# A change to a kernel

A Trainium2 kernel in raw Bass. Each change is traced through the code before it is run; then its result is given, and at the end why.

## The inputs

From the reference program:

~~~python
kernel_name = 'mk_conv_preact_d2_conv_nhwc256_f8c1e7'
~~~

The reference program's inputs, by name, type and shape:

~~~text
x: float32 [1, 128, 256, 256]
L0_conv_ln_w: float32 [128, 256, 256]
L0_conv_ln_b: float32 [128, 256, 256]
L0_conv_wq: float32 [256, 128]
L0_conv_wk: float32 [256, 128]
L0_conv_wv: float32 [256, 128]
L0_conv_wb: float32 [4, 128]
L0_conv_wg_w: float32 [256, 128]
L0_conv_wg_b: float32 [256]
L0_conv_wrep_w: float32 [128, 256]
L0_conv_wrep_b: float32 [128]
L1_conv_nonbatched_bias: float32 [1, 8, 256, 256]
L1_conv_Wq: float32 [256, 256]
L1_conv_Wk: float32 [256, 256]
L1_conv_Wv: float32 [256, 256]
L1_conv_Wg: float32 [256, 256]
L1_conv_gating_bias: float32 [256]
L1_conv_Wo: float32 [256, 256]
L1_conv_bo: float32 [256]
~~~

## The kernel

This version passes the check below. Parts that the changes do not touch are left out, as marked.

~~~python
from contextlib import ExitStack
import concourse.bass as bass
from concourse import mybir
ALU = mybir.AluOpType
ACT = mybir.ActivationFunctionType
AX = mybir.AxisListType
F32 = mybir.dt.float32
F16 = mybir.dt.float16
P = 128
BANK = 512
BIG = 3.0e38
GROUPS = 32
EPS_NORM = 1e-5
def wait(eng, sem, value):
    if isinstance(value, int) and value <= 0:
        return
    eng.wait_ge(sem, value)
def each_row(eng, rows, blk, row):
    n = rows // blk
    row(-1, blk - 1, False, False, True)
    for k in range(blk):
        row(0, k, k > 0, True, True)
    with eng.Fori(1, n - 1) as b:
        for k in range(blk):
            row(b, k, True, True, True)
    for k in range(blk):
        row(n - 1, k, True, True, k < blk - 1)
    row(n, 0, True, False, False)
BY_DVE = {4: (), 8: (4, 5, 6)}
def copied(eng, S, r, h, nh):
    mine = [n for n in range(nh) if (n in BY_DVE[nh]) == (h in BY_DVE[nh])]
    wait(eng, S["ptv" if h in BY_DVE[nh] else "pt"], r * len(mine) + mine.index(h) + 1)
def two_layers(nc, x, ln_w, ln_b, wq0, wk0, wv0, wg0, wb0, wg0_b, wrep, wrep_b,
               pair_bias1, wq1, wk1, wv1, wg1, wg1_b, wo1, bo1, ident, out):
    C, H, W = x.shape
    JT = W // P
    NH0 = wb0.shape[1]
    D0 = wq0.shape[1] // NH0
    NH1 = pair_bias1.shape[0]
    D1 = wq1.shape[1] // NH1
    D = W
    MT = wq0.shape[1] // P
    GS = W // GROUPS
    COUNT = float(C * H * GS)
    SCALE0 = float(D0) ** -0.5
    SCALE1 = float(D1) ** -0.5
    QR = 4
    CH = QR * W
    NCH = H // QR
    PR = 2
    PW = PR * W
    NP = H // PR
    NR1 = C
    BW = 32
    with ExitStack() as ctx:
        def sb(name, shape, dt=F32):
            return ctx.enter_context(nc.sbuf_tensor(name, shape, dt))
        def sem(name):
            return ctx.enter_context(nc.semaphore(name))
        ps = ctx.enter_context(nc.psum_tensor("ps", [P, 8, BANK], F32))
        psS = [ps[:, b, :].rearrange("p (t k) -> p t k", t=JT) for b in (0, 1)]
        psT = [ps[:, b, :].rearrange("p (t j) -> p t j", t=JT) for b in (2, 3)]
        psJ = [ps[:, b, :].rearrange("p (t j) -> p t j", t=2) for b in (4, 5, 6)]
        psO = ps[:, 7, :].rearrange("p (m j) -> p m j", m=2)
        psA = [ps[0:3 * BW, b:b + 2, :] for b in (0, 2)]
        ident_sb = sb("ident_sb", [P, P])
        ones = sb("ones", [P, P])
        wq0_sb, wk0_sb, wv0_sb, wg0_sb = (sb(n, [P, MT * P]) for n in ("wq0_sb", "wk0_sb", "wv0_sb", "wg0_sb"))
        wb0_sb = sb("wb0_sb", [P, BW])
        gb0 = sb("gb0", [P, MT])
        gb1 = sb("gb1", [P, MT])
        rb0 = sb("rb0", [P, 1])
        split0 = {n: sb(f"{n}0_parts", [P, 2, MT * P], F16) for n in "qkvg"}
        split1 = {n: sb(f"{n}1_parts", [P, 2, MT, D], F16) for n in "qkvg"}
        wrep_sb = sb("wrep_sb", [P, MT, C])
        wo1_parts = sb("wo1_parts", [P, 2, MT, D], F16)
        bo1_sb = sb("bo1_sb", [P, JT, D])
        nbias0 = sb("nbias0", [P, NH0, JT, W])
# ... lines 79 to 83 left out
        bias_parts = nc.dram_tensor("bias_parts", [3, NH0, H, W], F32, kind="Internal").ap()
        gsum = sb("gsum", [P, 2, GROUPS])
        gtot = sb("gtot", [P, 2, GROUPS])
        st = sb("st", [P, 8, GROUPS])
        tall = sb("tall", [P, 4])
        mean_r, rstd_r = sb("mean_r", [P, PR, W]), sb("rstd_r", [P, PR, W])
        parts_sb = abuf[:].rearrange("p a n (m t k) -> p a (n m) t k", t=JT, k=W)
        x_in, w_in, b_in, xln, xres, x1 = (
            sb(n, [P, 2, PW]) for n in ("x_in", "w_in", "b_in", "xln", "xres", "x1"))
        wq1_sb, wk1_sb, wv1_sb, wg1_sb = (buf[:, n].rearrange("p (t d) -> p t d", t=MT)
                                          for buf in (w_in, b_in) for n in range(2))
        wo1_sb = xln[:, 1].rearrange("p (t d) -> p t d", t=MT)
        sqr = sb("sqr", [P, PW])
        sum1 = sb("sum1", [P, 2, PW])
        xparts = sb("xparts", [P, 2, 2, PW], F16)
        qk_sb = sb("qk_sb", [P, 4, MT, W], F16)
        HH0, HH1 = P // D0, P // D1
        stacked = sb("stacked", [P, 2, HH1, 2, MT, W], F16)
        stacked1 = stacked[:]
        stacked0 = stacked1.rearrange("p b h s m w -> p b (h s) m w")[:, :, 0:3 * HH0].rearrange(
            "p b (h s) m w -> p b h s m w", s=3)
        th_sb = sb("th_sb", [P, 2, MT, W])
        v_sb = sb("v_sb", [P, 2, JT, MT * P])
        p_sb = sb("p_sb", [P, 4, JT, W])
        pT_sb = sb("pT_sb", [P, NH1, JT, W])
# ... lines 109 to 113 left out
        og_sb = sb("og_sb", [P, MT, W])
        og_parts = sb("og_parts", [P, 2, MT, W], F16)
        late = [pT_sb[:].rearrange("p (a n h) t k -> p a n (h t k)", a=2, n=2)[:, a] for a in range(2)]
        late.append(p_sb[:].rearrange("p (n h) t k -> p n (h t k)", n=2))
        xa, wa, ba = ([abuf[:, a, 0], abuf[:, a, 1], late[a][:, 0], late[a][:, 1]] for a in range(3))
        r_in, xn, r_b, y_sb = (buf[:, n].rearrange("p (b t d) -> p b t d", b=2, t=JT)
                               for buf in (ya, sq) for n in range(2))
        xnT = sb("xnT", [P, 2, MT, W], F16)
        x1_dram = nc.dram_tensor("x1_dram", [C, H, W], F32, kind="Internal").ap()
        sp_seen = sem("sp_seen")
        wb0_in = sem("wb0_in")
        weights_in = sem("weights_in")
        consts_set = sem("consts_set")
        setup_done = sem("setup_done")
        split_step = sem("split_step")
        a_loaded = [sem(f"a_loaded{k}") for k in range(4)]
        a_prod, a_sum, a_sq = sem("a_prod"), sem("a_sum"), sem("a_sq")
        a_mm, a_out = sem("a_mm"), sem("a_out")
        a_stored = [sem("a_stored0"), sem("a_stored1")]
        st_step, st_red, st_mm = sem("st_step"), sem("st_red"), sem("st_mm")
        st_var, st_sqrt = sem("st_var"), sem("st_sqrt")
        parts_in, bias_ready = sem("parts_in"), sem("bias_ready")
        stats_ready = [sem("stats_ready0"), sem("stats_ready1")]
        def layer_sems(n):
            names = ("s", "t", "av", "q", "k", "v", "g", "r", "out", "max", "exp", "qh", "qe", "kh", "ke", "ve", "ge",
                     "pt", "ptv", "den", "wide", "gr", "gate", "oh", "oe", "fin", "xh", "st", "nstep", "ln", "sstep", "res", "xt", "xte", "seen")
            return {k: sem(f"l{n}_{k}") for k in names}
        S0, S1 = layer_sems(0), layer_sems(1)
        l1_stacked = [sem(f"l1_stacked{hh}") for hh in range(P // D1)]
        c_loaded = [sem("c_loaded0"), sem("c_loaded1")]
        c_stored = [sem("c_stored0"), sem("c_stored1")]
        e_loaded = [sem("e_loaded0"), sem("e_loaded1")]
        e_stored = [sem("e_stored0"), sem("e_stored1")]
        def by_pair(a):
            return a.rearrange("c (p r) j -> p c (r j)", r=PR)
        def by_chunk(a):
            return a.rearrange("c (n r) j -> n c (r j)", r=QR)
        x_c, w_c, b_c = by_chunk(x), by_chunk(ln_w), by_chunk(ln_b)
# ... lines 152 to 155 left out
        weight_loads = [
            (ident_sb[:], ident), (wq0_sb[:], wq0), (wk0_sb[:], wk0), (wv0_sb[:], wv0), (wg0_sb[:], wg0),
            (wrep_sb[:], wrep.rearrange("(t p) o -> p t o", p=P)),
            (gb0[:], wg0_b), (gb1[:], wg1_b), (rb0[:], wrep_b),
# ... lines 160 to 167 left out
        WEIGHTS = 16 * len(weight_loads)
        CONSTS = 3
        SETUP_OPS = 4
        block = ctx.enter_context(nc.Block())
        @block.sync
        def _(sp):
            sp.wait_ge(consts_set, 1)
            sp.dma_start(wb0_sb[:, 0:NH0], wb0).then_inc(wb0_in, 16)
            def load_chunk(n, k):
                wait(sp, a_mm, n - 3)
                sp.sem_inc(sp_seen, 1)
                wait(sp, a_sum, n * 2 - 4)
                sp.dma_start(xa[k], x_c[n]).then_inc(a_loaded[k], 16)
                sp.dma_start(wa[k], w_c[n]).then_inc(a_loaded[k], 16)
                sp.dma_start(ba[k], b_c[n]).then_inc(a_loaded[k], 16)
            def store_products(n, par):
                wait(sp, a_out, n + 1)
                for a in range(3):
                    sp.dma_start(parts_c[n, a], prod[a * BW:a * BW + NH0, par]).then_inc(a_stored[par], 16)
# ... lines 187 to 213 left out
            def load_pair(p, par):
                wait(sp, S0["res"], p - 1)
                sp.dma_start(x_in[:, par], x_p[p]).then_inc(c_loaded[par], 16)
                sp.dma_start(w_in[:, par], w_p[p]).then_inc(c_loaded[par], 16)
                sp.dma_start(b_in[:, par], b_p[p]).then_inc(c_loaded[par], 16)
            def store_pair(p, par):
                wait(sp, S0["fin"], p * 2 + 2)
                sp.dma_start(x1_p[p], x1[:, par]).then_inc(c_stored[par], 16)
            def row0(b, k, prv, cur, nxt):
                r = b * 4 + k
                if cur and k % 2 == 0 and not (isinstance(b, int) and b * 2 + k // 2 + 2 >= NP):
                    load_pair(b * 2 + k // 2 + 2, k // 2)
                if nxt:
                    par = (k + 1) % 2
                    sp.wait_ge(S0["qe"], r + 2)
                    for hh in range(HH0):
                        for a in range(2):
                            sp.dma_start(stacked0[a * D0:(a + 1) * D0, par, hh, 0],
                                         qk_sb[hh * D0:(hh + 1) * D0, a]).then_inc(S0["st"], 16)
                    sp.wait_ge(S0["ke"], r + 2)
                    for hh in range(HH0):
                        for a in range(2):
                            sp.dma_start(stacked0[a * D0:(a + 1) * D0, par, hh, 1:3],
                                         qk_sb[hh * D0:(hh + 1) * D0, 2:4]).then_inc(S0["st"], 16)
                if prv and cur and k % 2 == 1 and not (isinstance(b, int) and b * 2 + k // 2 < 1):
                    store_pair(b * 2 + k // 2 - 1, (k // 2 + 1) % 2)
            sp.wait_ge(setup_done, SETUP_OPS)
            load_pair(0, 0)
            load_pair(1, 1)
            each_row(sp, H, 4, row0)
            store_pair(NP - 1, 1)
            for par in range(2):
                sp.wait_ge(c_stored[par], 16 * (NP // 2))
            def load_row(r, par):
                wait(sp, S1["res"], r - 1)
                sp.dma_start(r_in[:, par], x1_l[r]).then_inc(e_loaded[par], 16)
            def store_row(r, par):
                wait(sp, S1["fin"], r + 1)
                sp.dma_start(out_l[r], y_sb[:, par]).then_inc(e_stored[par], 16)
            def row1(b, k, prv, cur, nxt):
# ... lines 254 to 256 left out
                if cur and not (isinstance(r, int) and r + 2 >= NR1):
                    load_row(r + 2, k)
                if nxt:
                    par = (k + 1) % 2
                    sp.wait_ge(S1["ke"], r + 2)
                    for hh in range(HH1):
                        for n in range(HH1):
                            q, k_ = n // 2, 2 + n % 2
                            sp.dma_start(stacked1[n * D1:(n + 1) * D1, par, hh],
                                         qk_sb[hh * D1:(hh + 1) * D1, q:k_ + 1:k_ - q]
                                         ).then_inc(l1_stacked[hh], 16)
            load_row(0, 0)
            load_row(1, 1)
            each_row(sp, NR1, 2, row1)
            store_row(NR1 - 1, 1)
            for par in range(2):
                sp.wait_ge(e_stored[par], 16 * (NR1 // 2))
        @block.gpsimd
        def _(pool):
            nc.gpsimd.memset(wb0_sb[:], 0.0).then_inc(consts_set, 1)
# ... lines 277 to 281 left out
            nc.gpsimd.tensor_scalar(gb1[:], gb1[:], 0.5, 0.0, ALU.mult, ALU.add).then_inc(setup_done, 1)
            nc.gpsimd.tensor_scalar(wv0_sb[:], wv0_sb[:], 0.5, 0.0, ALU.mult, ALU.add).then_inc(split_step, 1)
            nc.gpsimd.tensor_scalar(wv1_sb[:], wv1_sb[:], 0.5, 0.0, ALU.mult, ALU.add).then_inc(split_step, 1)
            pool.wait_ge(split_step, 2)
            whole = [(wq0_sb, split0["q"]), (wk0_sb, split0["k"]), (wv0_sb, split0["v"]), (wg0_sb, split0["g"]),
                     (wq1_sb, split1["q"]), (wk1_sb, split1["k"]), (wv1_sb, split1["v"]), (wg1_sb, split1["g"]),
                     (wo1_sb, wo1_parts)]
# ... lines 289 to 295 left out
            def norm_pair(i, par):
                p = i * 2 + par
                pool.wait_ge(c_loaded[par], i * 48 + 48)
                wait(pool, S0["v"], p * 2 - 2)
                nc.gpsimd.tensor_tensor(xln[:, par], x_in[:, par], mean, ALU.subtract).then_inc(S0["nstep"], 1)
                pool.wait_ge(S0["nstep"], p * 5 + 1)
                nc.gpsimd.tensor_tensor(xln[:, par], xln[:, par], rstd, ALU.mult).then_inc(S0["nstep"], 1)
                pool.wait_ge(S0["nstep"], p * 5 + 2)
                nc.gpsimd.tensor_tensor(xln[:, par], xln[:, par], w_in[:, par], ALU.mult).then_inc(S0["nstep"], 1)
                pool.wait_ge(S0["nstep"], p * 5 + 3)
                nc.gpsimd.tensor_tensor(xln[:, par], xln[:, par], b_in[:, par], ALU.add).then_inc(S0["nstep"], 1)
                pool.wait_ge(S0["nstep"], p * 5 + 4)
                pool.sem_inc(S0["seen"], 1)
                nc.gpsimd.tensor_scalar(xparts[:, par, 0], xln[:, par], 1.0, 0.0, ALU.mult, ALU.add
                                        ).then_inc(S0["nstep"], 1)
                pool.wait_ge(S0["nstep"], p * 5 + 5)
                nc.gpsimd.tensor_tensor(xparts[:, par, 1], xln[:, par], xparts[:, par, 0], ALU.subtract
                                        ).then_inc(S0["ln"], 1)
            def sum_pair(i, par):
                p = i * 2 + par
                wait(pool, S0["fin"], p * 2 + 2)
                wait(pool, S0["sstep"], p * 3)
                nc.gpsimd.tensor_tensor(sqr[:], x1[:, par], x1[:, par], ALU.mult).then_inc(S0["sstep"], 1)
                nc.gpsimd.tensor_tensor(sum1[:, 0], sum1[:, 0], x1[:, par], ALU.add).then_inc(S0["sstep"], 1)
                pool.wait_ge(S0["sstep"], p * 3 + 1)
                nc.gpsimd.tensor_tensor(sum1[:, 1], sum1[:, 1], sqr[:], ALU.add).then_inc(S0["sstep"], 1)
            def residual_pair(i, par):
                p = i * 2 + par
                wait(pool, S0["fin"], p * 2 - 2)
                pool.sem_inc(S0["seen"], 1)
                nc.gpsimd.tensor_scalar(xres[:, par], x_in[:, par], 1.0, rb0[:, 0:1], ALU.mult, ALU.add
                                        ).then_inc(S0["res"], 1)
            pool.wait_ge(stats_ready[0], 1)
            for par in range(2):
# ... lines 330 to 340 left out
            def norm_row(i, par):
                r = i * 2 + par
                pool.wait_ge(e_loaded[par], i * 16 + 16)
                wait(pool, S1["xt"], r - 1)
                nc.gpsimd.tensor_tensor(xn[:, par], r_in[:, par], mean1, ALU.subtract).then_inc(S1["nstep"], 1)
                pool.wait_ge(S1["nstep"], r + 1)
                nc.gpsimd.tensor_tensor(xn[:, par], xn[:, par], rstd1, ALU.mult).then_inc(S1["ln"], 1)
            def residual_row(r, par):
                wait(pool, S1["fin"], r - 1)
                nc.gpsimd.tensor_tensor(r_b[:, par], r_in[:, par], bo1_sb[:], ALU.add).then_inc(S1["res"], 1)
            def split_outputs(r):
                wait(pool, S1["gate"], r + 1)
                pool.sem_inc(S1["seen"], 1)
                nc.gpsimd.tensor_scalar(og_parts[:, 0], og_sb[:], 1.0, 0.0, ALU.mult, ALU.add).then_inc(S1["oh"], 1)
                pool.wait_ge(S1["oh"], r + 1)
                nc.gpsimd.tensor_tensor(og_parts[:, 1], og_sb[:], og_parts[:, 0], ALU.subtract).then_inc(S1["oe"], 1)
            pool.wait_ge(stats_ready[1], 1)
            norm_row(0, 0)
# ... lines 359 to 375 left out
        def _(pe):
            mm = nc.tensor.matmul
            PARTS = ((0, 0), (0, 1), (1, 0))
            def products(i, k):
                n, par = i * 4 + k, k % 2
                wait(pe, a_out, n - 1)
                pe.wait_ge(a_loaded[k], i * 48 + 48)
                pe.wait_ge(a_prod, n + 1)
                for half in range(CH // BANK):
                    cols = slice(half * BANK, (half + 1) * BANK)
                    for a, src in enumerate((ya[:, par], wa[k], ba[k])):
                        last = mm(psA[par][a * BW:(a + 1) * BW, half, :], wb0_sb[:], src[:, cols],
                                  start=True, stop=True)
                last.then_inc(a_mm, 1)
# ... lines 390 to 395 left out
            def totals(k):
                pe.wait_ge(st_red, 2 * k + 2)
                mm(ps[:, 4, 0:2 * GROUPS], ones[:], gsum[:].rearrange("p s g -> p (s g)"),
                   start=True, stop=True).then_inc(st_mm, 1)
            pe.wait_ge(consts_set, CONSTS)
            totals(0)
            pe.wait_ge(weights_in, WEIGHTS)
            pe.wait_ge(setup_done, SETUP_OPS)
            pe.wait_ge(bias_ready, 1)
            def scores0(r, h, par):
                g = r * NH0 + h
                if h == 0:
                    pe.wait_ge(S0["st"], (r + 1) * (16 * 4 * HH0))
                wait(pe, S0["exp"], g * 2 - 2)
                m, hh = h // HH0, h % HH0
                for t in range(JT):
                    for a in range(2):
                        last = mm(psS[h % 2][:, t, :], stacked0[:, par, hh, 0, m, t * P:(t + 1) * P],
                                  stacked0[:, par, hh, 1 + a, m, :], start=(a == 0), stop=(a == 1))
                last.then_inc(S0["s"], 1)
            def scores1(r, h, par):
                g = r * NH1 + h
                m, hh = h % MT, h // MT
                if m == 0:
                    pe.wait_ge(l1_stacked[hh], (r + 1) * (16 * HH1))
                wait(pe, S1["exp"], g * 2 - 2)
                for t in range(JT):
                    last = mm(psS[h % 2][:, t, :], stacked1[:, par, hh, 0, m, t * P:(t + 1) * P],
                              stacked1[:, par, hh, 1, m, :], start=True, stop=True)
                last.then_inc(S1["s"], 1)
            def turn_probs(S, r, h, nh):
                pe.wait_ge(S["exp"], (r * nh + h) * 2 + 2)
                copied(pe, S, r if h >= 2 else r - 1, (h - 2) % nh, nh)
                for t in range(JT):
                    for u in range(JT):
                        last = nc.tensor.transpose(psT[h % 2][:, u, t * P:(t + 1) * P],
                                                   p_sb[:, h % 4, t, u * P:(u + 1) * P], ident_sb[:])
                last.then_inc(S["t"], 1)
            def weigh_values(S, r, half, nh, d, par):
# ... lines 435 to 438 left out
                if half == 0:
                    pe.wait_ge(S["ve"], r + 1)
                    wait(pe, S["gate"], r)
                for u in range(JT):
                    for h in range(first, end):
# ... lines 444 to 447 left out
            def turn_sums(S, r, bank):
                pe.wait_ge(S["wide"], r + 1)
                for m in range(MT):
                    for t in range(JT):
                        last = nc.tensor.transpose(psJ[bank][:, m, t * P:(t + 1) * P],
                                                   rwide[:, t, m * P:(m + 1) * P], ident_sb[:])
                last.then_inc(S["r"], 1)
            def row0(b, k, prv, cur, nxt):
# ... lines 456 to 458 left out
                def project(bank, w):
                    for m in range(MT):
                        for n, (a, c) in enumerate(PARTS):
                            last = mm(psJ[bank][:, m, :], w[:, a, m * P:(m + 1) * P], xr[c],
                                      start=(n == 0), stop=(n == 2))
                    return last
                for h in range(NH0):
                    if nxt and h == 0:
                        if k1 % 2 == 0:
                            pe.wait_ge(S0["ln"], (b + (k == 3)) * 2 + k1 // 2 + 1)
                        wait(pe, S0["ge"], r + 1)
                        project(0, split0["q"]).then_inc(S0["q"], 1)
                        wait(pe, S0["ve"], r + 1)
                        project(1, split0["k"]).then_inc(S0["k"], 1)
                    if cur:
                        scores0(r, h, k % 2)
                    if cur and h >= 2:
                        turn_probs(S0, r, h - 2, NH0)
                    if prv and h < 2:
                        turn_probs(S0, r - 1, h + 2, NH0)
                    if prv and h == 1:
                        weigh_values(S0, r - 1, 0, NH0, D0, (k - 1) % 2)
                        wait(pe, S0["fin"], r - 1)
                        turn_sums(S0, r - 1, 2)
                    if prv and h == 2:
                        weigh_values(S0, r - 1, 1, NH0, D0, (k - 1) % 2)
                    if nxt and h == 2:
                        pe.wait_ge(S0["qe"], r + 2)
                        project(0, split0["g"]).then_inc(S0["g"], 1)
                    if nxt and h == 3:
                        pe.wait_ge(S0["ke"], r + 2)
                        for t in range(JT):
                            for n, (a, c) in enumerate(PARTS):
                                last = mm(psJ[1][:, t, :], xr[a][:, t * P:(t + 1) * P], split0["v"][:, c, :],
                                          start=(n == 0), stop=(n == 2))
                        last.then_inc(S0["v"], 1)
                    if prv and h == 3:
                        pe.wait_ge(S0["gate"], r)
                        for m in range(MT):
                            last = mm(psJ[2][:, 0, :], wrep_sb[:, m, :], og_sb[:, m, :],
# ... lines 499 to 502 left out
            def row1(b, k, prv, cur, nxt):
                r = b * 2 + k
                par = (k + 1) % 2
                def project(bank, w):
                    for m in range(MT):
                        for c in range(MT):
                            for n, (a, e) in enumerate(PARTS):
                                last = mm(psJ[bank][:, m, :], w[:, a, c, m * P:(m + 1) * P], xnT[:, e, c, :],
                                          start=(c + n == 0), stop=(c == MT - 1 and n == 2))
                    return last
                for h in range(NH1):
                    if nxt and h == 0:
                        pe.wait_ge(S1["ln"], r + 2)
                        wait(pe, S1["ge"], r + 1)
                        for m in range(MT):
                            for t in range(JT):
                                last = nc.tensor.transpose(psJ[0][:, m, t * P:(t + 1) * P],
                                                           xn[:, par, t, m * P:(m + 1) * P], ident_sb[:])
                        last.then_inc(S1["xt"], 1)
                    if cur:
                        scores1(r, h, k % 2)
                    if cur and h >= 2:
                        turn_probs(S1, r, h - 2, NH1)
                    if prv and h < 2:
                        turn_probs(S1, r - 1, h + 6, NH1)
                    if prv and h == 0:
                        weigh_values(S1, r - 1, 0, NH1, D1, (k - 1) % 2)
                    if nxt and h == 1:
                        pe.wait_ge(S1["xte"], r + 2)
                        wait(pe, S1["ve"], r + 1)
                        project(1, split1["q"]).then_inc(S1["q"], 1)
                    if nxt and h == 2:
                        project(0, split1["k"]).then_inc(S1["k"], 1)
                    if prv and h == 3:
                        wait(pe, S1["fin"], r - 1)
                        turn_sums(S1, r - 1, 2)
                        weigh_values(S1, r - 1, 1, NH1, D1, (k - 1) % 2)
                    if nxt and h == 4:
                        pe.wait_ge(S1["qe"], r + 2)
                        for t in range(JT):
                            for c in range(MT):
# ... lines 544 to 548 left out
                    if nxt and h == 5:
                        pe.wait_ge(S1["ke"], r + 2)
                        project(0, split1["g"]).then_inc(S1["g"], 1)
                    if prv and h >= 6:
                        pe.wait_ge(S1["oe"], r)
                        t = h - 6
                        for m in range(MT):
# ... lines 556 to 564 left out
        def _(act):
            def chunk(i, k):
                n, par = i * 4 + k, k % 2
                act.wait_ge(a_loaded[k], i * 48 + 48)
                wait(act, a_sum, n * 2)
                nc.scalar.activation(sq[:, par], xa[k], ACT.Square).then_inc(a_sq, 1)
                act.wait_ge(a_mm, n + 1)
                wait(act, a_stored[par], (i * 2 + k // 2) * 48)
                nc.scalar.activation(prod[:, par].rearrange("p (h n) -> p h n", n=BANK), psA[par],
                                     ACT.Copy).then_inc(a_out, 1)
            for k in range(4):
                chunk(0, k)
# ... lines 577 to 579 left out
            def sqrt_of(col, n, count):
                act.wait_ge(st_var, count)
                nc.scalar.activation(st[:, col, 0:n], st[:, col - 1, 0:n], ACT.Sqrt).then_inc(st_sqrt, 1)
            sqrt_of(1, GROUPS, 1)
            sqrt_of(5, 1, 2)
            act.wait_ge(setup_done, SETUP_OPS)
            def exponentials(S, r, h, nh, par):
                act.wait_ge(S["max"], r * nh + h + 1)
                for t in range(JT):
                    nc.scalar.activation(p_sb[:, h % 4, t, :], psS[h % 2][:, t, :], ACT.Exp,
                                         bias=nmax[:, par, 2 * h + t:2 * h + t + 1], scale=-1.0,
                                         accum_out=rsum[:, par, 2 * h + t:2 * h + t + 1]).then_inc(S["exp"], 1)
            def copy_turned(S, g, h):
                act.wait_ge(S["t"], g + 1)
                nc.scalar.activation(pT_sb[:, h], psT[h % 2], ACT.Copy).then_inc(S["pt"], 1)
            def gates(S, r, bank, par, half_bias):
                act.wait_ge(S["g"], r + 1)
                wait(act, S["gr"], r - 1)
                for m in range(MT):
                    last = nc.scalar.activation(th_sb[:, par, m, :], psJ[bank][:, m, :], ACT.Tanh,
                                                bias=half_bias[:, m:m + 1], scale=0.5)
                last.then_inc(S["ge"], 1)
            def row0(b, k, prv, cur, nxt):
                r = b * 4 + k
                par = (k + 1) % 2
                for h in range(NH0):
                    if nxt and h == 0:
                        wait(act, S0["st"], (r + 1) * (16 * 4 * HH0))
                        act.wait_ge(S0["q"], r + 2)
                        nc.scalar.activation(qk_sb[:, 0], psJ[0], ACT.Copy, scale=-SCALE0).then_inc(S0["qh"], 1)
                        act.wait_ge(S0["k"], r + 2)
                        nc.scalar.activation(qk_sb[:, 2], psJ[1], ACT.Copy).then_inc(S0["kh"], 1)
                    if nxt and h == 3:
                        gates(S0, r + 1, 0, par, gb0)
                    if (cur and h >= 2) or (prv and h < 2):
                        copy_turned(S0, r * NH0 + h - 2, (h - 2) % NH0)
                    if cur:
                        exponentials(S0, r, h, NH0, k % 2)
            each_row(act, H, 4, row0)
            sqrt_of(1, GROUPS, 3)
            def row1(b, k, prv, cur, nxt):
                r = b * 2 + k
                par = (k + 1) % 2
                for h in range(NH1):
                    if nxt and h == 0:
                        act.wait_ge(S1["xt"], r + 2)
                        nc.scalar.activation(xnT[:, 0], psJ[0], ACT.Copy).then_inc(S1["xh"], 1)
                    if nxt and h == 2:
                        for hh in range(HH1):
                            wait(act, l1_stacked[hh], (r + 1) * (16 * HH1))
                        act.wait_ge(S1["q"], r + 2)
                        nc.scalar.activation(qk_sb[:, 0], psJ[1], ACT.Copy, scale=-SCALE1).then_inc(S1["qh"], 1)
                    if nxt and h == 3:
                        act.wait_ge(S1["k"], r + 2)
                        nc.scalar.activation(qk_sb[:, 2], psJ[0], ACT.Copy).then_inc(S1["kh"], 1)
                    if (cur and 2 <= h < 6) or (prv and h == 1):
                        copy_turned(S1, r * NH1 + h - 2, (h - 2) % NH1)
                    if nxt and h == 6:
                        gates(S1, r + 1, 0, par, gb1)
                    if cur:
                        exponentials(S1, r, h, NH1, k % 2)
            each_row(act, NR1, 2, row1)
        @block.vector
        def _(dve):
            nc.vector.memset(sum0[:], 0.0).then_inc(a_sum, 2)
            def chunk(i, k):
                n, par = i * 4 + k, k % 2
                dve.wait_ge(a_loaded[k], i * 48 + 48)
                wait(dve, a_mm, n - 1)
                nc.vector.tensor_tensor(ya[:, par], xa[k], wa[k], ALU.mult).then_inc(a_prod, 1)
                dve.wait_ge(a_sum, n * 2 + 2)
                nc.vector.tensor_tensor(sum0[:, 0], sum0[:, 0], xa[k], ALU.add).then_inc(a_sum, 1)
                dve.wait_ge(a_sq, n + 1)
                nc.vector.tensor_tensor(sum0[:, 1], sum0[:, 1], sq[:, par], ALU.add).then_inc(a_sum, 1)
# ... lines 654 to 659 left out
            def then(instruction):
                done[0] += 1
                instruction.then_inc(st_step, 1)
                dve.wait_ge(st_step, done[0])
            v = nc.vector
            mean, ex2, var = st[:, 6, :], st[:, 7, :], st[:, 0, :]
            def inverse_root(col, n, to):
                a, root, t = st[:, col, 0:n], st[:, col + 1, 0:n], st[:, col + 2, 0:n]
                then(v.reciprocal(to, root))
                then(v.tensor_tensor(t, to, to, ALU.mult))
                then(v.tensor_tensor(t, t, a, ALU.mult))
                then(v.tensor_scalar(t, t, -0.5, 1.5, ALU.mult, ALU.add))
                then(v.tensor_tensor(to, to, t, ALU.mult))
            def group_stats(sums, rows, k):
                for s in range(2):
                    v.tensor_reduce(gsum[:, s, :], sums[:, s, :].rearrange("p (r g e) -> p g r e", r=rows, e=GS),
                                    AX.XY, ALU.add).then_inc(st_red, 1)
                dve.wait_ge(st_mm, k + 1)
                then(v.tensor_scalar(st[:, 6:8, :], ps[:, 4, 0:2 * GROUPS].rearrange("p (s g) -> p s g", s=2),
                                     1.0 / COUNT, None, ALU.mult))
                then(v.tensor_tensor(st[:, 3, :], mean, mean, ALU.mult))
                then(v.tensor_tensor(st[:, 3, :], ex2, st[:, 3, :], ALU.subtract))
                then(v.tensor_scalar(st[:, 3, :], st[:, 3, :], 0.0, None, ALU.max))
            dve.wait_ge(a_sum, NCH * 2 + 2)
            group_stats(sum0, QR, 0)
            v.tensor_scalar(var, st[:, 3, :], EPS_NORM, None, ALU.add).then_inc(st_var, 1)
            dve.wait_ge(st_var, 1)
            dve.wait_ge(st_sqrt, 1)
# ... lines 688 to 703 left out
            def spread(r):
                for dst, src in ((mean_r, mean), (rstd_r, gr)):
                    then(v.tensor_copy(dst[:, r, :].rearrange("p (g e) -> p g e", e=GS),
                                       src.unsqueeze(2).to_broadcast([P, GROUPS, GS])))
# ... lines 708 to 722 left out
            def bias_and_max(S, r, h, nh, par, nbias):
                dve.wait_ge(S["s"], r * nh + h + 1)
                dve.sem_inc(S["seen"], 1)
                for t in range(JT):
                    last = v.tensor_tensor_reduce(psS[h % 2][:, t, :], psS[h % 2][:, t, :], nbias[:, h, t, :], 1.0, BIG,
                                           ALU.add, ALU.min, nmax[:, par, 2 * h + t:2 * h + t + 1])
                last.then_inc(S["max"], 1)
            def invert_sums(S, r, nh, par):
                dve.wait_ge(S["exp"], (r + 1) * nh * 2)
                v.reciprocal(rinv[:, 0:nh * JT], rsum[:, par, 0:nh * JT]).then_inc(S["den"], 1)
                dve.wait_ge(S["den"], r + 1)
                v.tensor_copy(rwide[:].rearrange("p t (h e) -> p t h e", h=nh),
                              rinv[:, 0:nh * JT].rearrange("p (h t) -> p t h", t=JT).unsqueeze(3)
                              .to_broadcast([P, JT, nh, MT * P // nh])).then_inc(S["wide"], 1)
            def gates_over_sums(S, r, bank, par):
                dve.wait_ge(S["r"], r + 1)
                dve.wait_ge(S["ge"], r + 1)
                v.scalar_tensor_tensor(out=gr_sb[:].rearrange("p m j -> p (m j)"),
                                       in0=th_sb[:, par].rearrange("p m j -> p (m j)"), scalar=1.0,
                                       in1=psJ[bank].rearrange("p m j -> p (m j)"),
                                       op0=ALU.add, op1=ALU.mult).then_inc(S["gr"], 1)
            def gate_outputs(S, r):
                dve.wait_ge(S["av"], (r + 1) * 2)
                dve.wait_ge(S["gr"], r + 1)
                v.tensor_tensor(og_sb[:], psO, gr_sb[:], ALU.mult).then_inc(S["gate"], 1)
            def copy_values(S, r, bank, par):
                dve.wait_ge(S["v"], r + 1)
                v.tensor_copy(v_sb[:, par], psJ[bank]).then_inc(S["ve"], 1)
            def low_part(dst, high, src, scale, done, sem_low, count):
                dve.wait_ge(done, count)
                v.scalar_tensor_tensor(out=dst.rearrange("p m j -> p (m j)"), in0=src.rearrange("p m j -> p (m j)"),
                                       scalar=scale, in1=high.rearrange("p m j -> p (m j)"),
                                       op0=ALU.mult, op1=ALU.subtract).then_inc(sem_low, 1)
            def row0(b, k, prv, cur, nxt):
                r = b * 4 + k
                par = (k + 1) % 2
                for h in range(NH0):
                    if nxt and h == 0:
                        low_part(qk_sb[:, 1], qk_sb[:, 0], psJ[0], -SCALE0, S0["qh"], S0["qe"], r + 2)
                    if prv and h == 3:
                        gate_outputs(S0, r - 1)
                    if cur:
                        bias_and_max(S0, r, h, NH0, k % 2, nbias0)
                    if prv and h == 0:
                        invert_sums(S0, r - 1, NH0, par)
                    if nxt and h == 0:
                        low_part(qk_sb[:, 3], qk_sb[:, 2], psJ[1], 1.0, S0["kh"], S0["ke"], r + 2)
                    if prv and h == 2:
                        gates_over_sums(S0, r - 1, 2, par)
                    if nxt and h == 3:
                        copy_values(S0, r + 1, 1, par)
                    if prv and h == 3:
                        kp = (k - 1) % 4
                        pair, half = kp // 2, kp % 2
                        dve.wait_ge(S0["out"], r)
                        if half == 0:
                            i = b - (k == 0)
                            dve.wait_ge(S0["res"], i * 2 + pair + 1)
                            wait(dve, S0["sstep"], (i * 2 + pair - 1) * 3)
                            wait(dve, c_stored[pair], i * 16)
                        v.tensor_tensor(x1[:, pair, half * W:(half + 1) * W], psJ[2][:, 0, :],
                                        xres[:, pair, half * W:(half + 1) * W], ALU.add).then_inc(S0["fin"], 1)
            each_row(dve, H, 4, row0)
            dve.wait_ge(S0["sstep"], NP * 3)
            group_stats(sum1, PR, 1)
            v.tensor_scalar(var, st[:, 3, :], EPS_NORM, None, ALU.add).then_inc(st_var, 1)
            dve.wait_ge(st_var, 3)
            dve.wait_ge(st_sqrt, 3)
            inverse_root(0, GROUPS, gr)
            spread(0)
            v.tensor_copy(tall[:, 3:4], gr[:, 0:1]).then_inc(stats_ready[1], 1)
            def row1(b, k, prv, cur, nxt):
                r = b * 2 + k
                par = (k + 1) % 2
                for h in range(NH1):
# ... lines 798 to 800 left out
                        bias_and_max(S1, r, h, NH1, k % 2, nbias1)
                    if nxt and h == 0:
                        low_part(xnT[:, 1], xnT[:, 0], psJ[0], 1.0, S1["xh"], S1["xte"], r + 2)
                    if (cur and h >= 6) or (prv and h == 0):
                        dve.wait_ge(S1["t"], r * NH1 + h - 1)
                        v.tensor_copy(pT_sb[:, (h - 2) % NH1], psT[h % 2]).then_inc(S1["ptv"], 1)
                    if prv and h == 1:
                        invert_sums(S1, r - 1, NH1, par)
                    if nxt and h == 2:
                        low_part(qk_sb[:, 1], qk_sb[:, 0], psJ[1], -SCALE1, S1["qh"], S1["qe"], r + 2)
                    if nxt and h == 3:
                        low_part(qk_sb[:, 3], qk_sb[:, 2], psJ[0], 1.0, S1["kh"], S1["ke"], r + 2)
                    if prv and h == 3:
                        gates_over_sums(S1, r - 1, 2, par)
                    if nxt and h == 5:
                        copy_values(S1, r + 1, 1, par)
                    if prv and h == 7:
                        dve.wait_ge(S1["out"], r)
                        dve.wait_ge(S1["res"], r)
                        wait(dve, e_stored[par], (b - (k == 0)) * 16)
                        v.tensor_tensor(y_sb[:, par], psJ[2], r_b[:, par], ALU.add).then_inc(S1["fin"], 1)
            each_row(dve, NR1, 2, row1)
def kernel(**inputs):
# ... lines 824 to 827 left out
    def a(name):
        return _np.asarray(inputs[name])
    def pairs_first(w):
        return w.reshape(w.shape[0], 4, 2, 32).transpose(0, 2, 1, 3).reshape(w.shape)
    C, H, W = a("x").shape[1:]
# ... lines 833 to 848 left out
    for name, array in given.items():
        array = _np.ascontiguousarray(array)
        arrays[f"in_{name}_dram"] = array
        args.append(nc.dram_tensor(f"in_{name}_dram", array.shape, _mybir.dt.from_np(array.dtype),
                                   kind="ExternalInput").ap())
    args.append(nc.dram_tensor("out_0_dram", (C, H, W), _mybir.dt.float32, kind="ExternalOutput").ap())
# ... lines 855 to 858 left out
~~~

## The check

Each version is built for the chip and then run in the instruction-level simulator with its race detector on. The run must end, and the outputs must be finite and agree with the reference within bounds. A version can fail by a data race, a semaphore race, a deadlock, NaN or inf, wrong values, a read of memory that it has not written, or a refusal by the build. The simulator fills memory that was never written with NaN and refuses most reads of bytes that still belong to an earlier tile. The race detector takes semaphore waits and drains, with what follows from them, as order. Queue order serves between TensorE's matmuls and transposes, except in the row-tile case below; on another engine it does not order a compute instruction's write after an earlier compute instruction's read, whatever the distance. It also counts as data races, when nothing orders them, two engines on one PSUM bank and 32-partition quadrant, reads included; two matmuls from different row tiles of one tiling mode into one bank and quadrant; and two Pool instructions in which different Q7 cores both read or both write the same 16 partitions, the cores being counted from each operand's start partition. A wait on an engine's compute instruction covers its earlier compute instructions. Most reads of SBUF or PSUM bytes last written under another tensor's name are refused, padding included.

## Change 1, to the kernel above

~~~diff
--- before.py
+++ after.py
@@ -65,7 +65,7 @@
         psA = [ps[0:3 * BW, b:b + 2, :] for b in (0, 2)]
         ident_sb = sb("ident_sb", [P, P])
         ones = sb("ones", [P, P])
-        wq0_sb, wk0_sb, wv0_sb, wg0_sb = (sb(n, [P, MT * P]) for n in ("wq0_sb", "wk0_sb", "wv0_sb", "wg0_sb"))
+        wq0_sb, wk0_sb = (sb(n, [P, MT * P]) for n in ("wq0_sb", "wk0_sb"))
         wb0_sb = sb("wb0_sb", [P, BW])
         gb0 = sb("gb0", [P, MT])
         gb1 = sb("gb1", [P, MT])
@@ -92,11 +92,12 @@
             sb(n, [P, 2, PW]) for n in ("x_in", "w_in", "b_in", "xln", "xres", "x1"))
         wq1_sb, wk1_sb, wv1_sb, wg1_sb = (buf[:, n].rearrange("p (t d) -> p t d", t=MT)
                                           for buf in (w_in, b_in) for n in range(2))
+        wv0_sb, wg0_sb = (xln[:, 0, n * MT * P:(n + 1) * MT * P] for n in range(2))
         wo1_sb = xln[:, 1].rearrange("p (t d) -> p t d", t=MT)
         sqr = sb("sqr", [P, PW])
         sum1 = sb("sum1", [P, 2, PW])
         xparts = sb("xparts", [P, 2, 2, PW], F16)
-        qk_sb = sb("qk_sb", [P, 4, MT, W], F16)
+        qk_sb = sb("qk_sb", [P, 2, 4, MT, W], F16)
         HH0, HH1 = P // D0, P // D1
         stacked = sb("stacked", [P, 2, HH1, 2, MT, W], F16)
         stacked1 = stacked[:]
@@ -229,12 +230,12 @@
                     for hh in range(HH0):
                         for a in range(2):
                             sp.dma_start(stacked0[a * D0:(a + 1) * D0, par, hh, 0],
-                                         qk_sb[hh * D0:(hh + 1) * D0, a]).then_inc(S0["st"], 16)
+                                         qk_sb[hh * D0:(hh + 1) * D0, par, a]).then_inc(S0["st"], 16)
                     sp.wait_ge(S0["ke"], r + 2)
                     for hh in range(HH0):
                         for a in range(2):
                             sp.dma_start(stacked0[a * D0:(a + 1) * D0, par, hh, 1:3],
-                                         qk_sb[hh * D0:(hh + 1) * D0, 2:4]).then_inc(S0["st"], 16)
+                                         qk_sb[hh * D0:(hh + 1) * D0, par, 2:4]).then_inc(S0["st"], 16)
                 if prv and cur and k % 2 == 1 and not (isinstance(b, int) and b * 2 + k // 2 < 1):
                     store_pair(b * 2 + k // 2 - 1, (k // 2 + 1) % 2)
             sp.wait_ge(setup_done, SETUP_OPS)
@@ -263,7 +264,7 @@
                         for n in range(HH1):
                             q, k_ = n // 2, 2 + n % 2
                             sp.dma_start(stacked1[n * D1:(n + 1) * D1, par, hh],
-                                         qk_sb[hh * D1:(hh + 1) * D1, q:k_ + 1:k_ - q]
+                                         qk_sb[hh * D1:(hh + 1) * D1, par, q:k_ + 1:k_ - q]
                                          ).then_inc(l1_stacked[hh], 16)
             load_row(0, 0)
             load_row(1, 1)
@@ -604,11 +605,11 @@
                 par = (k + 1) % 2
                 for h in range(NH0):
                     if nxt and h == 0:
-                        wait(act, S0["st"], (r + 1) * (16 * 4 * HH0))
+                        wait(act, S0["st"], r * (16 * 4 * HH0))
                         act.wait_ge(S0["q"], r + 2)
-                        nc.scalar.activation(qk_sb[:, 0], psJ[0], ACT.Copy, scale=-SCALE0).then_inc(S0["qh"], 1)
+                        nc.scalar.activation(qk_sb[:, par, 0], psJ[0], ACT.Copy, scale=-SCALE0).then_inc(S0["qh"], 1)
                         act.wait_ge(S0["k"], r + 2)
-                        nc.scalar.activation(qk_sb[:, 2], psJ[1], ACT.Copy).then_inc(S0["kh"], 1)
+                        nc.scalar.activation(qk_sb[:, par, 2], psJ[1], ACT.Copy).then_inc(S0["kh"], 1)
                     if nxt and h == 3:
                         gates(S0, r + 1, 0, par, gb0)
                     if (cur and h >= 2) or (prv and h < 2):
@@ -626,12 +627,12 @@
                         nc.scalar.activation(xnT[:, 0], psJ[0], ACT.Copy).then_inc(S1["xh"], 1)
                     if nxt and h == 2:
                         for hh in range(HH1):
-                            wait(act, l1_stacked[hh], (r + 1) * (16 * HH1))
+                            wait(act, l1_stacked[hh], r * (16 * HH1))
                         act.wait_ge(S1["q"], r + 2)
-                        nc.scalar.activation(qk_sb[:, 0], psJ[1], ACT.Copy, scale=-SCALE1).then_inc(S1["qh"], 1)
+                        nc.scalar.activation(qk_sb[:, par, 0], psJ[1], ACT.Copy, scale=-SCALE1).then_inc(S1["qh"], 1)
                     if nxt and h == 3:
                         act.wait_ge(S1["k"], r + 2)
-                        nc.scalar.activation(qk_sb[:, 2], psJ[0], ACT.Copy).then_inc(S1["kh"], 1)
+                        nc.scalar.activation(qk_sb[:, par, 2], psJ[0], ACT.Copy).then_inc(S1["kh"], 1)
                     if (cur and 2 <= h < 6) or (prv and h == 1):
                         copy_turned(S1, r * NH1 + h - 2, (h - 2) % NH1)
                     if nxt and h == 6:
@@ -758,7 +759,7 @@
                 par = (k + 1) % 2
                 for h in range(NH0):
                     if nxt and h == 0:
-                        low_part(qk_sb[:, 1], qk_sb[:, 0], psJ[0], -SCALE0, S0["qh"], S0["qe"], r + 2)
+                        low_part(qk_sb[:, par, 1], qk_sb[:, par, 0], psJ[0], -SCALE0, S0["qh"], S0["qe"], r + 2)
                     if prv and h == 3:
                         gate_outputs(S0, r - 1)
                     if cur:
@@ -766,7 +767,7 @@
                     if prv and h == 0:
                         invert_sums(S0, r - 1, NH0, par)
                     if nxt and h == 0:
-                        low_part(qk_sb[:, 3], qk_sb[:, 2], psJ[1], 1.0, S0["kh"], S0["ke"], r + 2)
+                        low_part(qk_sb[:, par, 3], qk_sb[:, par, 2], psJ[1], 1.0, S0["kh"], S0["ke"], r + 2)
                     if prv and h == 2:
                         gates_over_sums(S0, r - 1, 2, par)
                     if nxt and h == 3:
@@ -807,9 +808,9 @@
                     if prv and h == 1:
                         invert_sums(S1, r - 1, NH1, par)
                     if nxt and h == 2:
-                        low_part(qk_sb[:, 1], qk_sb[:, 0], psJ[1], -SCALE1, S1["qh"], S1["qe"], r + 2)
+                        low_part(qk_sb[:, par, 1], qk_sb[:, par, 0], psJ[1], -SCALE1, S1["qh"], S1["qe"], r + 2)
                     if nxt and h == 3:
-                        low_part(qk_sb[:, 3], qk_sb[:, 2], psJ[0], 1.0, S1["kh"], S1["ke"], r + 2)
+                        low_part(qk_sb[:, par, 3], qk_sb[:, par, 2], psJ[0], 1.0, S1["kh"], S1["ke"], r + 2)
                     if prv and h == 3:
                         gates_over_sums(S1, r - 1, 2, par)
                     if nxt and h == 5:
~~~

### Trace

1. Hunks in order.
 - `wv0_sb`, `wg0_sb` lose their own tensors.
 - They become `xln[:, 0, n*MT*P:(n+1)*MT*P]`, and `qk_sb` becomes `[P, 2, 4, MT, W]` F16.
 - SP `row0`: the `stacked0` DMAs read `qk_sb[..., par, ...]`.
 - SP `row1`: the `stacked1` DMAs read the same buffer by `par`.
 - ACT `row0`: the wait on `S0["st"]` drops from `(r + 1) * (16 * 4 * HH0)` to `r * (...)`; writes go to `par`.
 - ACT `row1`: the waits on `l1_stacked[hh]` drop from `(r + 1)` to `r` rows; writes go to `par`.
 - DVE `row0` and `row1`: `low_part` reads and writes `qk_sb[:, par, ...]`.

2. Shapes. The kernel name gives W = 256. `BY_DVE` has keys 4 and 8, so NH0 = 4 and NH1 = 8. `w_in[:, n]` of 2*W = 512 floats viewed with t = MT and d = 256 gives MT = 2. Then D0 = 64, HH0 = 2, D1 = 32, HH1 = 4. `wv0_sb` is `xln[:, 0, 0:256]` and `wg0_sb` is `xln[:, 0, 256:512]`. `wo1_sb` is `xln[:, 1]`. There is no overlap.

3. Space. Two tensors of 1024 bytes go and `qk_sb` grows from 4096 to 8192 bytes, so the net is +2048 bytes per partition. `abuf`, `nbias1`, `ya`, `sq` and others are declared in left-out lines, so no exact total can be formed. Growth is small.

4. Does a later write of `xln[:, 0]` hit a pending read of the weights? The Pool scales `wv0_sb[:]` and splits it through `whole`. `norm_pair(0, 0)` then writes `xln[:, 0]`. Before that it runs `pool.wait_ge(c_loaded[par], i * 48 + 48)`. Those DMAs are issued after `sp.wait_ge(setup_done, SETUP_OPS)`. The loads overwrite `w_in` and `b_in`, which hold layer 1's weights, so that wait has to stand behind the splits. The increments in lines 289 to 295 are left out. `wo1_sb`, last in `whole`, already rests on this chain in `xln[:, 1]`. The PE reads only `split0["v"]` and `split0["g"]`. Reads and writes use one tensor name, `xln`. The printed lines close this.

5. Indices of `qk_sb`. For row r+1, every engine uses `par = (k + 1) % 2`. At r = -1, k is 3 in `row0` and 1 in `row1`, so par = 0. ACT, DVE and SP agree at r = 0 (par 1) and r = 1 (par 0). In `row1`, the slice `par, q:k_ + 1:k_ - q` still picks two planes, such as 0 and 2. Dim 0 remains the partition slice. The operands are legal.

6. The count on `S0["st"]`. Per row SP issues 2 * HH0 = 4 DMAs after `qe` and 4 after `ke`, each adding 16, so 128 per row. `16 * 4 * HH0` = 128 agrees. ACT writing row r+1 reuses the buffer of row r-1, and `r * 128` is the total of rows 0 to r-1. As a plain total this is the right number for the buffer.

7. Does a wait on this total still name particular DMAs? `S0["st"]` is one semaphore for all rows. The Trainium skill's page on DMA bandwidth and descriptors states that when two DMAs in flight share a semaphore, the later one's early completions can fill the earlier one's count, and that completion is not FIFO per issuing engine. So rows r and r+1 must not be in flight together while `pe.wait_ge(S0["st"], (r + 1) * (16 * 4 * HH0))` waits for row r.

8. Before the change, at iteration r ACT waited for `(r + 1) * 128` before writing `qk_sb` for row r+1. With `S0["qh"]`, then `S0["qe"]`, then SP's `sp.wait_ge(S0["qe"], r + 2)`, every DMA of row r had landed before a DMA of row r+1 was issued.

9. After the change, first trips.
 - r = -1: the row 0 projections, `qh`, `qe` = 1, 4 query DMAs. Then `kh`, `ke` = 1, 4 key DMAs. `st` heads for 128.
 - r = 0, ACT: `wait(act, S0["st"], 0)` is skipped by `value <= 0`. It waits for `S0["q"]` >= 2.
 - r = 0, PE: `project(0, split0["q"])` stands before `scores0`. It waits on `S0["ln"]` if k1 is even, then `wait(pe, S0["ge"], 1)`. The key projection waits for `ve` >= 1. None of these implies that row 0's DMAs landed. The PE's earlier `pe.wait_ge(S0["ke"], 1)` shows only that row 0's key planes were computed.
 - r = 0, DVE: `low_part(qk_sb[:, par, 1], ...)` comes before `bias_and_max` for h = 0. It waits only for `qh` >= 2 and raises `qe` to 2.
 - SP passes `qe` >= 2 and issues row 1's 4 query DMAs on `S0["st"]`, with no wait for row 0's 4 key DMAs.
 - PE `scores0(0, 0, 0)` waits for `st` >= 128. Up to 64 units from row 1's query DMAs can stand in for row 0's key DMAs.

10. Could something else hold row 1's query DMAs back? SP's `load_pair` waits on `S0["res"]`, raised by the Pool, which does not wait on `st`. At r = 0 `store_pair` is not reached. `ge` and `ve` of row 0 come from ACT `gates` and DVE `copy_values` at r = -1, also without `st`. The left-out lines 456 to 458 of the PE's `row0` are not seen; the only printed PE wait on `st` is in `scores0`, after the query projection in program order. Nothing printed orders the two groups.

11. Middle trip, r = 5. ACT waits for 640, rows 0 to 4. The PE waits for 768 to read row 5. Row 6's query DMAs need `qe` >= 7, whose chain holds only 640 from ACT. Row 5's keys and row 6's queries can be in flight together, and 768 can be met by either. The ACT wait of 640 is no stronger: row 5's query DMAs can already count towards it. The last row has no successor to issue, so its own total is unambiguous.

12. Layer 1. `l1_stacked[hh]` gains 64 per row from 4 DMAs. `scores1` waits for `(r + 1) * 64` at m == 0, that is at h = 0, 2, 4, 6 for hh = 0 to 3. Row r+1's DMAs are issued after `ke`, which DVE raises at h = 3. The key projection at PE h = 2 follows the waits for hh = 0 and 1 only. For hh = 2 and 3, row r+1's increments can precede the PE's waits at h = 4 and 6. The old ACT wait at h = 2 over every `hh` for `(r + 1)` rows excluded this; the new one does not.

13. Is `stacked0` overwritten early? Row r+1 reuses the slot of row r-1. The PE projects row r+1 after `scores0` of row r-1, and `q`, `qh`, `qe` carry that order to SP. This closes, so no separate reuse fault appears there.

14. Weighing. The alias into `xln` and the indices hold. The removed row of slack was also what kept two rows' DMAs from sharing `S0["st"]` in flight. The ambiguous wait is met first at row 0's `scores0`, and the orders permit it on every run. A data race on `stacked0` or `qk_sb` is its consequence, so it ranks behind it. The forecast is a semaphore race: a wait that increments of different rows can meet.

Verdict before the run: it fails with a semaphore race (chance of passing: 6 in 100).

### Result

The version failed with a semaphore race.

~~~text
SemaphoreRace: PE (I-1086) waits for semaphore $153 l0_st >= 128, which can be met by SP (I-302) (incremented it to 16), SP (I-303) (incremented it to 32), SP (I-304) (incremented it to 48), SP (I-305) (incremented it to 64), SP (I-307) (incremented it to 80), SP (I-308) (incremented it to 96), SP (I-309) (incremented it to 112), SP (I-310) (incremented it to 128) and also by SP (I-304) (incremented it to 48), SP (I-305) (incremented it to 64), SP (I-307) (incremented it to 80), SP (I-308) (incremented it to 96), SP (I-309) (incremented it to 112), SP (I-310) (incremented it to 128), SP (I-316) (incremented it to 144), SP (I-317) (incremented it to 160): on hardware the wait may pass after either.
~~~

## Trying a fix

Step 9 found it: `l0_st >= 128` on PE is met with I-316 and I-317, row 1's query DMAs, in place of I-302 and I-303. Step 12 shows the same slip in `l1_stacked`. A repair needs one semaphore per buffer parity; restoring ACT's wait would undo the double buffering.

~~~diff
--- before.py
+++ after.py
@@ -141,5 +141,6 @@
             return {k: sem(f"l{n}_{k}") for k in names}
         S0, S1 = layer_sems(0), layer_sems(1)
-        l1_stacked = [sem(f"l1_stacked{hh}") for hh in range(P // D1)]
+        l0_stacked = [sem(f"l0_stacked{par}") for par in range(2)]
+        l1_stacked = [[sem(f"l1_stacked{par}_{hh}") for hh in range(P // D1)] for par in range(2)]
         c_loaded = [sem("c_loaded0"), sem("c_loaded1")]
         c_stored = [sem("c_stored0"), sem("c_stored1")]
@@ -231,10 +232,10 @@
                         for a in range(2):
                             sp.dma_start(stacked0[a * D0:(a + 1) * D0, par, hh, 0],
-                                         qk_sb[hh * D0:(hh + 1) * D0, par, a]).then_inc(S0["st"], 16)
+                                         qk_sb[hh * D0:(hh + 1) * D0, par, a]).then_inc(l0_stacked[par], 16)
                     sp.wait_ge(S0["ke"], r + 2)
                     for hh in range(HH0):
                         for a in range(2):
                             sp.dma_start(stacked0[a * D0:(a + 1) * D0, par, hh, 1:3],
-                                         qk_sb[hh * D0:(hh + 1) * D0, par, 2:4]).then_inc(S0["st"], 16)
+                                         qk_sb[hh * D0:(hh + 1) * D0, par, 2:4]).then_inc(l0_stacked[par], 16)
                 if prv and cur and k % 2 == 1 and not (isinstance(b, int) and b * 2 + k // 2 < 1):
                     store_pair(b * 2 + k // 2 - 1, (k // 2 + 1) % 2)
@@ -266,5 +267,5 @@
                             sp.dma_start(stacked1[n * D1:(n + 1) * D1, par, hh],
                                          qk_sb[hh * D1:(hh + 1) * D1, par, q:k_ + 1:k_ - q]
-                                         ).then_inc(l1_stacked[hh], 16)
+                                         ).then_inc(l1_stacked[par][hh], 16)
             load_row(0, 0)
             load_row(1, 1)
@@ -407,5 +408,5 @@
                 g = r * NH0 + h
                 if h == 0:
-                    pe.wait_ge(S0["st"], (r + 1) * (16 * 4 * HH0))
+                    pe.wait_ge(l0_stacked[par], (r - par + 2) * (16 * 2 * HH0))
                 wait(pe, S0["exp"], g * 2 - 2)
                 m, hh = h // HH0, h % HH0
@@ -419,5 +420,5 @@
                 m, hh = h % MT, h // MT
                 if m == 0:
-                    pe.wait_ge(l1_stacked[hh], (r + 1) * (16 * HH1))
+                    pe.wait_ge(l1_stacked[par][hh], (r - par + 2) * (8 * HH1))
                 wait(pe, S1["exp"], g * 2 - 2)
                 for t in range(JT):
@@ -606,5 +607,5 @@
                 for h in range(NH0):
                     if nxt and h == 0:
-                        wait(act, S0["st"], r * (16 * 4 * HH0))
+                        wait(act, l0_stacked[par], (r + 1 - par) * (16 * 2 * HH0))
                         act.wait_ge(S0["q"], r + 2)
                         nc.scalar.activation(qk_sb[:, par, 0], psJ[0], ACT.Copy, scale=-SCALE0).then_inc(S0["qh"], 1)
@@ -628,5 +629,5 @@
                     if nxt and h == 2:
                         for hh in range(HH1):
-                            wait(act, l1_stacked[hh], r * (16 * HH1))
+                            wait(act, l1_stacked[par][hh], (r + 1 - par) * (8 * HH1))
                         act.wait_ge(S1["q"], r + 2)
                         nc.scalar.activation(qk_sb[:, par, 0], psJ[1], ACT.Copy, scale=-SCALE1).then_inc(S1["qh"], 1)
~~~

Rows r and r+1 now count apart. Row r+2 shares row r's semaphore, but its DMAs follow ACT's wait for row r. The PE's first waits are 128 and 64; ACT's are zero for rows 0 and 1, then 128 and 64. Five semaphores are added. The risks are a hidden user of the old names and another order that the stronger ACT wait supplied; the printed chains show none, so a pass is likely. Chance of passing: 88 in 100.

The patched version passed the check.

The pass confirms the layer 0 cause. It does not show that the `l1_stacked` hunks were needed, since no run tested them alone, and the patched version was not run on a chip. The patch cures the fault and keeps the change's overlap; row r+2 still waits for row r. "Five semaphores are added" is false: two for `l0_stacked` and four more for `l1_stacked` make six. "A repair needs one semaphore per buffer parity" is too strict: a wait by SP for all of row r's increments, before it issues row r+1's DMAs, would also order them and leave ACT's relaxed wait as it is. The name `"st"` stays, unused in the printed lines.

## Why change 1 failed

The deciding rule is the check's: a wait must not be satisfiable by different sets of increments, unless the extra ones are ordered after the wait or after the increments it counted. The Trainium skill's page on DMA bandwidth and descriptors gives the chip side. Before the change, ACT's wait for `(r + 1)` rows gave that order.

A chip could be harmed: `scores0` could read `stacked0` before row 0's data lands.

The trace in hindsight. The deciding step was 9, with 7 supplying the rule and 8 naming what the old wait protected.

Step 14 has it backwards in "The removed row of slack": the change removed a row of waiting and so added slack.

Step 9's example, row 1 standing in "for row 0's key DMAs", is possible. The message's alternative instead leaves out two of row 0's query DMAs.

Step 12's second fault, in `l1_stacked`, was never reported by a run. It follows from the printed lines for hh 2 and 3, but SP's lines 254 to 256, which stand before these DMAs, are left out and may order them for later rows. The patched version counts the two rows apart there as well.

The patched version keeps the `xln` aliases and the two-slot `qk_sb`, settling steps 3 to 5 for the check. Steps 3, 4, 10 and 12 rested partly on left-out lines.

To carry over. When a buffer that DMAs read is doubled and its reuse wait is relaxed by one row, check whether that wait also kept two rows' DMAs from being in flight on one semaphore. If so, a running total on it no longer identifies which row has landed.
